# A change to a kernel

A Trainium2 kernel in raw Bass. Each change is traced through the code before it is run; then its result is given, and at the end why.

## The inputs

From the reference program:

~~~python
kernel_name = 'mk_sandwich_d1_jaxref_r8_31ab17'
~~~

The reference program's inputs, by name, type and shape:

~~~text
L0_attn_x: float32 [8, 256, 256]
L0_attn_w_qkv: float32 [3072, 256]
L0_attn_w_o: float32 [256, 2048]
L0_attn_qn_g: float32 [128]
L0_attn_qn_b: float32 [128]
L0_attn_kn_g: float32 [128]
L0_attn_kn_b: float32 [128]
L0_ffn_gate_w: float32 [8, 256]
L0_ffn_w_gate: float32 [8, 256, 176]
L0_ffn_w_up: float32 [8, 256, 176]
L0_ffn_w_down: float32 [8, 176, 256]
L0_ffn_shgate_w: float32 [256]
L0_ffn_shw_gate: float32 [256, 352]
L0_ffn_shw_up: float32 [256, 352]
L0_ffn_shw_down: float32 [352, 256]
~~~

## The kernel

This version passes the check below. Parts that the changes do not touch are left out, as marked.

~~~python
from contextlib import ExitStack
import concourse.bass as bass
from concourse import mybir
ALU = mybir.AluOpType
ACT = mybir.ActivationFunctionType
AXX = mybir.AxisListType.X
F32 = mybir.dt.float32
F32R = mybir.dt.float32r
NB = 8
S = 256
HID = 256
H = 16
HKV = 4
D = 128
NE = 8
# ... lines 16 to 21 left out
NG = NB * HKV
NU = 2 * NG
NHEAD = NB * H
# ... lines 25 to 27 left out
TOPK = 2
NTOK = NB * S
NLIST = NE * NTOK
NRT = (TOPK * NTOK - NE) // 128 + NE
NBEHIND = NRT - TOPK * NTOK // 128
NROW = NLIST + 128 * NBEHIND
RW = HID + 4
TOK2, SLOT1, WDIFF, WSEC = range(HID, RW)
NSH = 2 * HE
SHUP = 2 * NSH
NKT = 3
SWN = 2 * SHUP + NKT * HID
SWPART = [(0, SHUP), (SHUP, 2 * SHUP), (2 * SHUP, SWN)]
HA, HP = 128, 256
EA = 2 * NSH
EB = EA + HID
EH = EB + HID
ELO = EH
# ... lines 46 to 53 stand in the diff
ITEM.update({R0 + j: ("R", j) for j in range(NRT)})
# ... lines 55 to 72 stand in the diff
LATE = LS + 6
STEPS = NHEAD + LATE + 2
QFIRST = 6
MEAN = {(2, 0): 2, (2, 1): 3, (3, 0): 6, (3, 1): 7}
CENTRE = {(2, 0): 4, (2, 1): 4, (3, 0): 8, (3, 1): 8}
HI = {(2, 0): 4, (2, 1): 5, (3, 0): 8, (3, 1): 9}
LO = {(2, 0): 5, (2, 1): 6, (3, 0): 9, (3, 1): 10}
WOS = [5, 6, 7, 8, 9, 10, 11, 12]
ZERO = 16
SWHI = [120, 121, 131]
PARTS = [(0, 512, 0, 4), (512, 768, 4, 5)]
ROUNDS = [(0, 3), (3, 2)]
def is_head(s, lag):
    return 0 <= s - LS - lag < NHEAD
def span(t):
    return slice(128 * t, 128 * t + 128 * (t + 1))
def program(nc, x_d, wqkv_d, wo_d, gb_d, sw_d, ew_d, cs_d, const_d, route_d, spare_d, out_d):
    with ExitStack() as ctx:
# ... lines 91 to 96 left out
        def f(ap):
            return ap.bitcast(F32)
# ... lines 99 to 103 left out
        W = sb("W", [128, 32256], F32R)
# ... lines 105 to 138 left out
        pQ = pb("pQ", 1024)
# ... lines 140 to 142 left out
        pA = pb("pA", 512)
# ... lines 144 to 159 left out
        ew_raw = [part(ropes, z * EH, EH) for z in range(3)]
# ... lines 161 to 167 left out
        for c, (a, b) in enumerate(CHUNKS):
# ... lines 169 to 189 left out
        EAT = 2 * SWN
        ew = [part(W, EAT + x * EW, EW) for x in range(NE)]
# ... lines 192 to 198 left out
        ractb = [part(ropes, YRING * HID + i * HP, HP) for i in range(2)]
        yl = [part(stage, 0, 1024), part(stage, 1024, 1024), part(ropes, 0, 1024), part(ropes, 1024, 1024),
              part(ropes, 2048, 1024), part(ropes, 3648, 1024), part(stage, 2048, 1024), part(stage, 3072, 1024)]
        yl = [y.rearrange("p (t c) -> p t c", t=2) for y in yl]
        oh = sb("oh", [128, NT, NE], F32R)
        csum = sb("csum", [128, len(CHUNKS), NE], F32R)
        uptri = sb("uptri", [128, 128], F32R)
        one = sb("one", [128, 2], F32R)
        ones = one[:, 0:1].to_broadcast([128, 128])
        rw = sb("rw", [128, 2, 2, NR], F32R)
        slots = sb("slots", [128, TOPK, NT], mybir.dt.uint32)
        st2 = sb("st2", [128, 2, 6])
        mv2 = sb("mv2", [128, 4, 2, 2])
        lr2 = sb("lr2", [128, 4, 2])
        nb2 = sb("nb2", [128, 4, 2])
        pX2 = [pQ[:, 512 * z:512 * z + 256] for z in range(2)]
        pR = [pQ[:, 512 * z:512 * z + NSH] for z in range(2)]
# ... lines 216 to 222 stand in the diff
        pU = pS[0][:, 0:NSH]
        pAT = pP[:, 0:384]
        pD = pO[:, 0:256]
        pRT = pA[:, 0:256]
        pY = pS[1][:, 0:256]
        s_dx = [sem(f"s_dx{b}") for b in range(NB // 2 + 1)]
        s_dwq = [sem(f"s_dwq{i}") for i in range(5)]
        s_dconst, s_dtab = sem("s_dconst"), sem("s_dtab")
        s_dwo = [sem("s_dwo0"), sem("s_dwo1")]
        s_dsw, s_droute, s_zeroed = sem("s_dsw"), sem("s_droute"), sem("s_zeroed")
        s_dew = [sem(f"s_dew{z}") for z in range(2)]
        s_scat = sem("s_scat")
        s_dxg = [sem(f"s_dxg{z}") for z in range(4)]
        s_dys = [sem(f"s_dys{z}") for z in range(YRING)]
        s_dyl = [sem(f"s_dyl{p}") for p in range(NPAIR)]
        s_out = sem("s_out")
        s_ln1T, s_qkT, s_pT, s_ln2T, s_hU, s_xT, s_uT, s_rT = (
# ... lines 240 to 244 left out
        s_wmean_a, s_wqhi, s_spread, s_wohi, s_swhi, s_ewhi = (
            sem(n) for n in ("s_wmean_a", "s_wqhi", "s_spread", "s_wohi", "s_swhi", "s_ewhi"))
# ... lines 247 to 255 left out
        s_t2, s_v, s_qT, s_masked, s_max, s_rinv, s_PT, s_aT, s_wo = (
            sem(n) for n in ("s_t2", "s_v", "s_qT", "s_masked", "s_max", "s_rinv", "s_PT", "s_aT", "s_wo"))
# ... lines 258 to 260 left out
        s_ones, s_route, s_oh, s_csum, s_gap, s_chain, s_placed, s_slots, s_list = (
            sem(n) for n in ("s_ones", "s_route", "s_oh", "s_csum", "s_gap", "s_chain", "s_placed", "s_slots",
                             "s_list"))
        s_logit, s_ewlo_d, s_ewhalf, s_uact, s_ulo, s_xlo, s_ract, s_rlo = (
            sem(n) for n in ("s_logit", "s_ewlo_d", "s_ewhalf", "s_uact", "s_ulo", "s_xlo", "s_ract", "s_rlo"))
# ... lines 266 to 269 left out
        s_add, s_mul, s_rope, s_swlo, s_ewlo_p, s_shalf, s_zrow, s_weq, s_wsel, s_ysum = (
            sem(n) for n in ("s_add", "s_mul", "s_rope", "s_swlo", "s_ewlo_p", "s_shalf", "s_zrow", "s_weq",
# ... lines 272 to 278 left out
        def wait_ewlo(e, x):
            low_d = sorted(ELO_D.values())
            if x in low_d:
                e.wait_ge(s_ewlo_d, low_d.index(x) + 1)
            else:
                e.wait_ge(s_ewlo_p, [y for y in range(NE) if y not in low_d].index(x) + 1)
        def wait_place(e, x):
            if x < 3:
                e.wait_ge(s_qkv, 4 * NG)
            elif x < 7:
                e.wait_ge(s_oproj, (NHEAD - 12, NHEAD - 4, NHEAD, NHEAD)[x - 3])
            else:
                e.wait_ge(s_pv, NHEAD // 2)
# ... lines 292 to 297 left out
        def _(e):
# ... lines 299 to 321 left out
            for y in range(5):
                r = slice(y * NROW // 640, (y + 1) * NROW // 640)
# ... lines 324 to 328 left out
            def load_ew(x):
                if x >= 2:
                    e.wait_ge(s_dew[x % 2], 16 * (x // 2))
                if x < 3:
                    e.wait_ge(s_rope, NU)
                else:
                    wait_ewlo(e, x - 3)
                    e.wait_ge(s_ewhalf, x - 2)
                e.dma_start(ew_raw[x % 3], ew_d[:, x * EH:(x + 1) * EH]).then_inc(s_dew[x % 2], 16)
# ... lines 338 to 364 left out
        def _(e):
# ... lines 366 to 370 left out
            def ln1_T(b):
# ... lines 372 to 376 left out
                else:
                    e.wait_ge(s_aT, 8 * (b - 1))
                for kk in range(2):
                    for t in range(2):
                        p = e.transpose(pA[:, kk * 256 + t * 128:kk * 256 + t * 128 + 128],
                                        hrow[:, t, kk * 128:kk * 128 + 128], ident)
                p.then_inc(s_ln1T, 1)
            def qkv(u, y):
# ... lines 385 to 389 left out
                if u > 0 and y == 0:
                    e.wait_ge(s_t2, 2 * u - 1)
                if u > 0 and y == 1:
                    e.wait_ge(s_v, u)
                for kk in range(2):
# ... lines 395 to 398 left out
                    p = mm3(pQ[:, c0:c1], [hT[:, b % 2, i, kk, t * 128:t * 128 + 128] for i in range(2)],
# ... lines 400 to 432 left out
            def pv(i):
                G = i // 2
                out = pA[:, :].rearrange("p (j c) -> p j c", j=2)
                e.wait_ge(s_PT, 2 * i + 2)
                if i % 2 == 0:
                    e.wait_ge(s_v, 2 * G + 2)
                if i > 0:
                    e.wait_ge(s_aT, i)
# ... lines 441 to 446 left out
                if 2 * i + 13 == 119:
                    e.wait_ge(s_placed, 1)
# ... lines 449 to 451 left out
            def out_proj(n):
                b, h = divmod(n, H)
                if n % 2 == 0:
                    e.wait_ge(s_aT, n // 2 + 1)
                if b == 0:
                    e.wait_ge(s_wo, h // 2 + 1)
                elif h == 0:
                    e.wait_ge(s_osb, b)
                for t in range(2):
                    c = 256 * (n % 2) + 128 * t
                    p = mm3(pO[:, 256 * t:256 * t + 256], [aT[:, y, c:c + 128] for y in range(2)],
                            [WO[:, y, h, :] for y in range(2)], h == 0 and t == 0, t == 1)
                p.then_inc(s_oproj, 1)
            def ln2_T(b):
                e.wait_ge(s_h2row, 2 * b + 2)
                if b == NB - 2:
                    e.wait_ge(s_t2, 2 * NU)
# ... lines 469 to 474 stand in the diff
                                        rows[:, 2 * b + t, kk * 128:kk * 128 + 128], ident)
                p.then_inc(s_ln2T, 1)
            def logits(b):
                e.wait_ge(s_h2, b + 1)
                if b != NB - 2:
                    e.wait_ge(s_aT, min(15 + 8 * b, NHEAD // 2))
                if b == 0:
                    e.wait_ge(s_ones, 4)
                left = hT[:, (b + 1) % 2, :, :, :]
                for t in range(2):
                    for kk in range(2):
                        at = slice(t * 128, t * 128 + 128)
                        e.matmul(pL[b][:, t, :], left[:, 0, kk, at], rw[:, kk, :, :].rearrange("p i r -> p (i r)"),
                                 start=kk == 0, stop=False, skip_group_check=True)
                        p = e.matmul(pL[b][:, t, 0:NR], left[:, 1, kk, at], rw[:, kk, 0, :], start=False,
                                     stop=kk == 1, skip_group_check=True)
                p.then_inc(s_logits, 1)
            def u_rows(m):
# ... lines 493 to 499 stand in the diff
                    e.wait_ge(s_hUlo, m - 1)
                e.wait_ge(s_h2row, m + 1)
                for kk in range(2):
                    p = e.transpose(pX2[m % 2][:, kk * 128:kk * 128 + 128], rows[:, m, kk * 128:kk * 128 + 128], ident)
                p.then_inc(s_hU, 1)
            def u_gate(m):
                if m == 0:
                    e.wait_ge(s_swlo, len(SWHI))
                    e.wait_ge(s_qT, 2 * NU)
                elif m == UFIRST:
                    e.wait_ge(s_xlo, NRT)
                else:
                    e.wait_ge(s_usilu, m)
                e.wait_ge(s_hUlo, m + 1)
                for kk in range(2):
                    p = mm3(pG, [h2T[m][:, i, kk, :] for i in range(2)], [gate_w(i, kk) for i in range(2)], kk == 0,
                            kk == 1)
                p.then_inc(s_ugate, 1)
            def u_up(m):
                if m == 0:
                    e.wait_ge(s_max, NHEAD)
# ... lines 521 to 526 left out
            def u_T(m):
                e.wait_ge(s_uact, m + 1)
                if m == 0:
                    e.wait_ge(s_PT, NHEAD)
                else:
                    e.wait_ge(s_ulo, m)
                for k in range(NKT):
                    p = e.transpose(pAT[:, k * 128:k * 128 + 128], actb[m % 2][:, k * 128:k * 128 + 128], ident)
                p.then_inc(s_uT, 1)
            def u_down(m):
                e.wait_ge(s_ulo, m + 1)
                if m == 0:
                    e.wait_ge(s_osb, NB)
                else:
                    e.wait_ge(s_shared, m)
                for k in range(NKT):
                    p = mm3(pD, [aTs[m % 2][:, i, k * 128:k * 128 + 128] for i in range(2)],
                            [shdown_w(i, k) for i in range(2)], k == 0, k == NKT - 1)
                p.then_inc(s_udown, 1)
            def places(c):
                a, b = CHUNKS[c]
# ... lines 548 to 558 stand in the diff
                p = e.matmul(out, uptri[:, :], oh[:, a:b, :], start=True, stop=False,
                             skip_group_check=True)
                if c > 0:
                    p = e.matmul(out, ones,
                                 csum[:, c - 1:c, :].to_broadcast([128, b - a, NE]), start=False, stop=False,
                                 skip_group_check=True)
                for t in range(b - a - 1):
                    p = e.matmul(out[:, t + 1:b - a, :], ones,
                                 oh[:, a + t:a + t + 1, :].to_broadcast([128, b - a - 1 - t, NE]), start=False,
                                 stop=t == b - a - 2, skip_group_check=True)
                p.then_inc(s_pos, 1)
            def counts():
                e.wait_ge(s_csum, len(CHUNKS))
                e.matmul(pCnt, ones, csum[:, LASTC, :], start=True, stop=True, skip_group_check=True).then_inc(s_cnt, 1)
            place_of = {}
            def expert_place(j):
                place_of[j] = e.value_load(rlist[0:1, 1, j:j + 1], min_val=EAT, max_val=EAT + (NE - 1) * EW)
            def expert(j, at, n):
                return W[:, bass.ds(place_of[j], EW)][:, at:at + n]
            def x_T(j):
                e.wait_ge(s_dxg[j % 4], 16 * (j // 4 + 1))
                if j == 0:
                    e.wait_ge(s_usilu, UFIRST)
                else:
                    e.wait_ge(s_xlo, j)
                for kk in range(2):
                    p = e.transpose(pX[:, kk * 128:kk * 128 + 128], xg[j % XRING][:, kk * 128:kk * 128 + 128], ident)
                p.then_inc(s_xT, 1)
# ... lines 587 to 593 stand in the diff
                e.wait_ge(s_xlo, j + 1)
                if j < 2:
                    e.wait_ge(s_hUlo, UFIRST)
                else:
                    e.wait_ge(s_ract, j - 1)
                for kk in range(2):
                    p = mm3(pR[j % 2], [xT[j % 2][:, i, kk, :] for i in range(2)],
                            [expert(j, i * ELO + kk * NSH, NSH) for i in range(2)], kk == 0, kk == 1)
                p.then_inc(s_rup, 1)
                if j + 1 < NRT:
                    expert_place(j + 1)
            def r_T(j):
                e.wait_ge(s_ract, j + 1)
                if j == 0:
                    e.wait_ge(s_aT, NHEAD // 2)
                else:
                    e.wait_ge(s_rlo, j)
                for k in range(2):
                    p = e.transpose(pRT[:, k * 128:k * 128 + 128], ractb[j % 2][:, k * 128:k * 128 + 128], ident)
                p.then_inc(s_rT, 1)
            def r_down(j):
                e.wait_ge(s_rlo, j + 1)
                if j >= 1:
                    e.wait_ge(s_y, j)
                hi, lo = (aTr[j % 2][:, i, :] for i in range(2))
                mm3(pY, (hi[:, 0:128], lo[:, 0:128]), [expert(j, at, HID) for at in (EA, ELO + EA)], True, False)
                for i, a in enumerate((hi, lo)):
                    p = e.matmul(pY, a[:, 128:256], expert(j, EB, HID), start=False, stop=i == 1, skip_group_check=True)
                p.then_inc(s_rdown, 1)
            def ffn(q):
                kind, i = item(q)
                before, h = item(q - 1)
                before2, g = item(q - 2)
# ... lines 627 to 632 stand in the diff
                    u_rows(0)
                if kind == "U" and i == UFIRST:
                    u_rows(UFIRST)
                if kind != "R" and before == "R":
                    r_T(h)
                if kind == "U":
                    u_gate(i)
                if kind != "R" and before == "R":
                    r_down(h)
                if kind == "U" and after == "U":
                    u_rows(i + 1)
                if before2 == "U":
                    u_down(g)
                if before == "U":
# ... lines 647 to 656 stand in the diff
                    x_T(k)
                if kind == "R":
                    r_up(i)
                    if before == "R":
                        r_T(h)
                    if before2 == "R":
                        r_down(g)
            ln1_T(0)
            for s in range(STEPS):
                n = s - LS
                tu, tr = divmod(s - 5, 2)
                if s < QFIRST:
                    qkv(s // 2, s % 2)
                if 0 <= tu < NU:
                    qk_T(tu, tr)
                if is_head(s, 0):
                    scores(n)
                if QFIRST <= s < 2 * NU:
# ... lines 675 to 692 left out
                if s in COUNT and s < U0:
                    places(COUNT[s])
# ... lines 695 to 698 left out
        def _(e):
# ... lines 700 to 715 left out
            def ln1_hi(b):
# ... lines 717 to 721 left out
                e.activation(hT[:, b % 2, 0, :, :], pA[:, :].rearrange("p (k c) -> p k c", k=2),
                             ACT.Copy).then_inc(s_hThi, 1)
            def rope(u, y):
# ... lines 725 to 730 left out
                if y == 1:
                    e.activation(vh[:, G % 4, t, 0, :], pQ[:, QKW:GW], ACT.Copy)
                for h in range(h0, h1):
                    a = e.activation(t2[:, z, h * D:h * D + D], pQ[:, h * D:h * D + D], ACT.Square,
# ... lines 735 to 758 left out
            def pv_hi(i):
# ... lines 760 to 762 left out
                e.activation(aT[:, 0, :], pA[:, :], ACT.Copy).then_inc(s_aThi, 1)
# ... lines 764 to 777 left out
            def ew_hi(x):
                e.wait_ge(s_dew[x % 2], 16 * (x // 2 + 1))
                wait_place(e, x)
                e.activation(ew[x][:, 0:EH], ew_raw[x % 3][:, 0:EH], ACT.Copy).then_inc(s_ewhi, 1)
# ... lines 782 to 797 left out
            def u_rows_hi(m):
# ... lines 799 to 801 left out
                else:
                    e.wait_ge(s_score, NHEAD)
                e.activation(h2T[m][:, 0, :, :], pX2[m % 2].rearrange("p (k c) -> p k c", k=2),
                             ACT.Copy).then_inc(s_hUhi, 1)
            def choice(c):
                a, b = CHUNKS[c]
                e.wait_ge(s_gap, c + 1)
                e.activation(rows[:, a:b, WDIFF:WDIFF + 1].rearrange("p t c -> p (t c)"), gap[c], ACT.Tanh,
                             scale=0.5).then_inc(s_wdiff, 1)
# ... lines 811 to 814 left out
            def u_silu(m):
                e.wait_ge(s_ugate, m + 1)
                if m == UFIRST:
# ... lines 818 to 826 left out
            def u_out(m):
                e.wait_ge(s_udown, m + 1)
                if m == 0:
                    e.wait_ge(s_qkT, 2 * NU)
# ... lines 831 to 842 left out
            def r_silu(j):
# ... lines 844 to 846 left out
                else:
                    e.wait_ge(s_uact, UFIRST)
# ... lines 849 to 854 left out
            def r_out(j):
                e.wait_ge(s_rdown, j + 1)
                e.wait_ge(s_wsel, j // 4 + 1)
                if j >= YRING:
                    e.wait_ge(*ys_done(j - YRING))
                e.activation(yb[j % YRING], pY, ACT.Copy, scale=wsel[:, j % 16:j % 16 + 1]).then_inc(s_y, 1)
            def last_apply(p):
                e.wait_ge(s_nb2, NB + p // 2 + 1)
                for t in range(2):
                    a = e.activation(yl[p][:, t, 0:HID], yl[p][:, t, 0:HID], ACT.Identity, bias=nb2[:, p % 4, t:t + 1],
                                     scale=lr2[:, p % 4, t:t + 1])
                a.then_inc(s_fapp, 1)
            def ffn(q):
                kind, i = item(q)
                before, h = item(q - 1)
                before2, g = item(q - 2)
                after, k = item(q + 1)
# ... lines 872 to 879 stand in the diff
                    u_rows_hi(0)
                if kind != "R" and before == "R":
                    r_out(f3)
                    r_out(g)
                if kind == "U" and i == UFIRST:
                    u_rows_hi(i)
                if kind != "R" and before == "R":
                    r_hi(h)
                if kind == "U":
                    u_silu(i)
                if kind != "R" and before == "R":
                    r_out(h)
                if kind == "U" and after == "U":
                    u_rows_hi(i + 1)
                if before2 == "U":
                    u_out(g)
                if before == "U":
                    u_hi(h)
                if q == TLAST:
                    logit_lo(NB - 1)
                if after == "R":
                    x_hi(k)
                if kind == "R":
                    if before3 == "R":
                        r_out(f3)
# ... lines 905 to 911 stand in the diff
                if q in EHI:
                    ew_hi(EHI[q])
                if q - 1 in PAIR and PAIR[q - 1] % 2 == 1:
                    last_apply(PAIR[q - 1] - 1)
                    last_apply(PAIR[q - 1])
            wq_mean(0, 1)
            wq_hi(0, 0)
            wq_hi(0, 1)
            ln1_hi(0)
            wq_mean(1, 0)
            wq_mean(1, 1)
            spread(0, "A")
            spread(0, "C")
            for s in range(STEPS):
                n = s - LS
                tu, tr = divmod(s - 5, 2)
                if QFIRST <= s <= 2 * NU:
# ... lines 929 to 946 left out
                if 0 <= tu < NU:
# ... lines 948 to 980 left out
        def _(e):
# ... lines 982 to 990 left out
            def ln1_apply(b):
# ... lines 992 to 994 left out
                for t in range(2):
                    a = e.tensor_scalar(hrow[:, t, :], X[:, 2 * b + t, :], mv[:, t, 0:1], lr[:, t:t + 1], ALU.subtract,
                                        ALU.mult)
                a.then_inc(s_hrow, 1)
            def ln1_lo(b):
                e.wait_ge(s_hThi, b + 1)
                e.tensor_tensor(hT[:, b % 2, 1, :, :], pA[:, :].rearrange("p (k c) -> p k c", k=2),
                                f(hT[:, b % 2, 0, :, :]), ALU.subtract).then_inc(s_hT, 1)
# ... lines 1003 to 1009 left out
            def wq_centre(g, kk):
# ... lines 1011 to 1015 left out
                e.tensor_tensor(qk, qk, wmean[:, g, 5 * kk:5 * kk + 5].unsqueeze(2).to_broadcast([128, 5, D]),
                                ALU.subtract).then_inc(s_wcen, 1)
            def wq_lo(g, kk):
                e.wait_ge(s_wqhi, 2 * g + kk + 1)
                e.tensor_tensor(WQ[:, g, 1, kk, :], raw_q[g][:, kk, :], f(WQ[:, g, 0, kk, :]),
                                ALU.subtract).then_inc(s_wqlo_d, 1)
# ... lines 1022 to 1040 left out
            def rope(u, y):
# ... lines 1042 to 1047 left out
                e.tensor_tensor(t1[:, z3, h0 * D:h1 * D], pQ[:, h0 * D:h1 * D],
                                TA[:, t, h0:h1, :].rearrange("p h d -> p (h d)"), ALU.mult)
                src = pQ[:, h0 * D:h1 * D].rearrange("p (h s d) -> p h s d", s=2, d=64)
                dst = t2[:, z, h0 * D:h1 * D].rearrange("p (h s d) -> p h s d", s=2, d=64)
                tab = TC[:, t, h0:h1, :].rearrange("p h (s d) -> p h s d", s=2)
                e.tensor_tensor(dst, src[:, :, ::-1, :], tab, ALU.mult).then_inc(s_t2, 1)
                if y == 1:
                    e.tensor_tensor(vh[:, G % 4, t, 1, :], pQ[:, QKW:GW], f(vh[:, G % 4, t, 0, :]),
                                    ALU.subtract).then_inc(s_v, 1)
            def qT_lo(u, r):
# ... lines 1058 to 1061 left out
                e.tensor_tensor(dst[1], pT[:, 0:n * 128].rearrange("p (h c) -> p h c", h=n), f(dst[0]),
                                ALU.subtract).then_inc(s_qT, 1)
# ... lines 1064 to 1077 left out
            def probs_lo(n):
                e.wait_ge(s_PThi, n + 1)
                e.tensor_tensor(PT[:, 1, n % 2, :], pP[:, 0:384], f(PT[:, 0, n % 2, :]),
                                ALU.subtract).then_inc(s_PT, 1)
            def pv_lo(i):
                e.wait_ge(s_aThi, i + 1)
                e.tensor_tensor(aT[:, 1, :], pA[:, :], f(aT[:, 0, :]), ALU.subtract).then_inc(s_aT, 1)
            def wo_lo(i):
                e.wait_ge(s_wohi, i + 1)
                e.tensor_tensor(WO[:, 1, 2 * i:2 * i + 2, :], wo_raw[i], f(WO[:, 0, 2 * i:2 * i + 2, :]),
                                ALU.subtract).then_inc(s_wo, 1)
# ... lines 1089 to 1097 left out
            def out_scale(b):
                e.wait_ge(s_olr, b + 1)
                for t in range(2):
                    a = e.tensor_scalar(osb[:, t, :], osb[:, t, :], mv[:, 2 + t, 0:1], lr[:, 2 + t:3 + t], ALU.subtract,
                                        ALU.mult)
                a.then_inc(s_oscale, 1)
            def out_add(b):
                e.wait_ge(s_oscale, b + 1)
                e.tensor_tensor(X[:, 2 * b:2 * b + 2, :], X[:, 2 * b:2 * b + 2, :], osb[:, :, :], ALU.add).then_inc(s_res, 1)
            def router_constants():
                e.wait_ge(s_droute, 16)
                e.tensor_scalar(one[:, :], uptri_raw[:, 0:2], 0.0, 1.0, ALU.mult, ALU.add).then_inc(s_ones, 1)
                e.wait_ge(s_ones, 1)
                e.tensor_copy(uptri[:, :], uptri_raw).then_inc(s_ones, 1)
                e.tensor_copy(rw[:, :, 0, :], rw_raw).then_inc(s_ones, 1)
                e.wait_ge(s_ones, 3)
                e.tensor_tensor(rw[:, :, 1, :], rw_raw, f(rw[:, :, 0, :]), ALU.subtract).then_inc(s_ones, 1)
            def ew_lo(x):
                e.wait_ge(s_ewhi, x + 1)
                e.tensor_tensor(ew[x][:, ELO:EW], ew_raw[x % 3][:, 0:EB], f(ew[x][:, 0:EB]),
                                ALU.subtract).then_inc(s_ewlo_d, 1)
            def ew_half(x):
                b = slice(EB, EH)
                e.wait_ge(s_ewhi, x + 1)
                e.tensor_tensor(ew[x][64:128, b], ew_raw[x % 3][64:128, b], f(ew[x][64:128, b]),
                                ALU.subtract).then_inc(s_ewhalf, 1)
            def shared_half(k, a, b):
                e.wait_ge(s_sgate, k + 1)
                e.tensor_scalar(sgate[:, a:b], sgate[:, a:b], 0.5, 0.5, ALU.mult, ALU.add).then_inc(s_shalf, 1)
            def pads():
                e.wait_ge(s_swlo, len(SWHI))
                for z in range(2):
                    e.memset(actb[z][:, NSH:384], 0.0)
            def norm_aggr(k):
                e.wait_ge(s_bn2, k + 1)
                if 4 <= k < NB + 4:
                    e.wait_ge(s_nb2, k - 3)
                elif k >= 4:
                    e.wait_ge(s_nb2, NB + (k - NB - 4) // 2 + 1)
                for t in range(2):
                    a = e.bn_aggr(mv2[:, k % 4, t, :], st2[:, t, :])
                a.then_inc(s_aggr2, 1)
            def ln2_stats(b):
                e.wait_ge(s_res, b + 1)
                if b >= 1:
                    e.wait_ge(s_aggr2, b)
# ... lines 1144 to 1147 left out
            def ln2_lo(b):
                e.wait_ge(s_h2hi, b + 1)
                e.tensor_tensor(hT[:, (b + 1) % 2, 1, :, :], pB[b].rearrange("p (k c) -> p k c", k=2),
                                f(hT[:, (b + 1) % 2, 0, :, :]), ALU.subtract).then_inc(s_h2, 1)
# ... lines 1152 to 1155 left out
            def u_rows_lo(m):
                e.wait_ge(s_hUhi, m + 1)
                e.tensor_tensor(h2T[m][:, 1, :, :], pX2[m % 2].rearrange("p (k c) -> p k c", k=2),
                                f(h2T[m][:, 0, :, :]), ALU.subtract).then_inc(s_hUlo, 1)
# ... lines 1160 to 1165 left out
            def u_lo(m):
                e.wait_ge(s_uhi, m + 1)
                e.tensor_tensor(aTs[m % 2][:, 1, :], pAT, f(aTs[m % 2][:, 0, :]), ALU.subtract).then_inc(s_ulo, 1)
            def to_all(c, v):
                a, b = CHUNKS[c]
                return v.unsqueeze(2).to_broadcast([128, b - a, NE])
            def route_max(c, y):
                a, b = CHUNKS[c]
                src = (L[:, a:b, 0:NE], lw[c])[y]
                at = 9 * c + 5 * y
                if y == 0:
                    e.wait_ge(s_logit, b // 2)
                    if c == 1:
                        e.wait_ge(s_rope, NU)
                        e.wait_ge(s_qkT, 2 * NU)
# ... lines 1181 to 1187 left out
            def route_first(c, y):
                a, b = CHUNKS[c]
# ... lines 1190 to 1199 left out
            def route_next(c):
                a, b = CHUNKS[c]
# ... lines 1202 to 1204 left out
            def route_gap(c):
                a, b = CHUNKS[c]
                e.tensor_tensor(gap[c], m12[c][:, 0, :], m12[c][:, 1, :], ALU.subtract).then_inc(s_gap, 1)
                e.wait_ge(s_chain, 5 * c + 2)
                e.tensor_tensor(oh[:, a:b, :], oh12[c][:, 0, :, :], oh12[c][:, 1, :, :], ALU.add).then_inc(s_oh, 1)
            def route_count(c):
                a, b = CHUNKS[c]
# ... lines 1212 to 1228 left out
            def ends(c, col):
                a, b = CHUNKS[c]
                return rows[:, a:b, col:col + 1].rearrange("p t c -> p (t c)")
            def place_read(c):
                a, b = CHUNKS[c]
                e.wait_ge(s_pos, c + 1)
                if c == LASTC:
                    e.wait_ge(s_cnt, 1)
                e.tensor_tensor(place[c], pPos[c], ebase.unsqueeze(1).to_broadcast([128, b - a, NE]),
                                ALU.add).then_inc(s_placed, 1)
            def place_own(c):
                a, b = CHUNKS[c]
                e.wait_ge(s_placed, c + 1)
# ... lines 1242 to 1245 left out
            def place_ends(c):
                a, b = CHUNKS[c]
# ... lines 1248 to 1252 left out
            def tile_ends():
                k = 5 * len(CHUNKS)
# ... lines 1255 to 1262 left out
            def tile_list():
                k = 5 * len(CHUNKS)
                e.wait_ge(s_chain, k + 4)
                e.tensor_tensor(cum39, end8.unsqueeze(1).to_broadcast([128, NRT, NE]),
                                jrow.unsqueeze(2).to_broadcast([128, NRT, NE]), ALU.is_le).then_inc(s_chain, 1)
                e.wait_ge(s_chain, k + 5)
                e.tensor_reduce(ej, cum39, AXX, ALU.add).then_inc(s_chain, 1)
                e.wait_ge(s_chain, k + 6)
                e.tensor_scalar(wj, ej, float(NE - 1), float(EW), ALU.min, ALU.mult).then_inc(s_chain, 1)
                e.tensor_tensor(cum39, cum39, n8.unsqueeze(1).to_broadcast([128, NRT, NE]), ALU.mult).then_inc(s_chain, 1)
                e.wait_ge(s_chain, k + 8)
                e.tensor_scalar(rlist[:, 1, :], wj, float(EAT), None, ALU.add)
                e.tensor_reduce(bj, cum39, AXX, ALU.add).then_inc(s_chain, 1)
                e.wait_ge(s_chain, k + 9)
                e.scalar_tensor_tensor(bj, bj, -128.0, jrow, ALU.mult, ALU.add).then_inc(s_chain, 1)
                e.wait_ge(s_chain, k + 10)
                e.scalar_tensor_tensor(own, ej, float(NTOK), bj, ALU.mult, ALU.add).then_inc(s_chain, 1)
                e.wait_ge(s_chain, k + 11)
                e.tensor_copy(rlist[:, 0, :], own).then_inc(s_list, 1)
            def x_lo(j):
                e.wait_ge(s_xhi, j + 1)
                e.tensor_tensor(xT[j % 2][:, 1, :, :], pX.rearrange("p (k c) -> p k c", k=2),
                                f(xT[j % 2][:, 0, :, :]), ALU.subtract).then_inc(s_xlo, 1)
# ... lines 1286 to 1296 left out
            def r_lo(j):
                e.wait_ge(s_rhi, j + 1)
                e.tensor_tensor(aTr[j % 2][:, 1, :], pRT, f(aTr[j % 2][:, 0, :]), ALU.subtract).then_inc(s_rlo, 1)
# ... lines 1300 to 1313 left out
            def ffn(q):
# ... lines 1315 to 1319 left out
                if q == TLAST:
                    ln2_lo(NB - 1)
                if q == U0:
                    u_rows_lo(0)
                if kind == "U" and i == UFIRST:
# ... lines 1325 to 1331 left out
                if q == TLAST:
# ... lines 1333 to 1354 left out
                    route_max(0, 1)
                if q == 113:
                    route_first(0, 1)
                if q == 114:
                    route_hot(0, 1)
                if q == 115:
                    route_gap(0)
                if q == 116:
                    route_count(0)
                if q == 120:
                    place_own(0)
                if q == 122:
                    place_ends(0)
                if q == S6 + 10:
                    route_first_choice(1)
                if q == S6 + 11:
                    route_second_choice(1)
# ... lines 1372 to 1402 stand in the diff
                    last_add(PAIR[q - 2] - 1)
                    last_add(PAIR[q - 2])
            ln1_stats(0)
            wq_mean00()
            wq_centre(0, 0)
            ln1_apply(0)
            wq_centre(0, 1)
            ln1_lo(0)
            wq_lo(0, 1)
            table0("A")
            table0("C")
            wq_centre(1, 0)
            wq_centre(1, 1)
            table0("B")
            for s in range(STEPS):
                n = s - LS
                tu, tr = divmod(s - 5, 2)
# ... lines 1420 to 1440 left out
                if 0 <= tu < NU:
                    qT_lo(tu, tr)
                if QFIRST <= s <= 2 * NU:
# ... lines 1444 to 1474 left out
        def _(e):
# ... lines 1476 to 1482 left out
            def rope(u):
# ... lines 1484 to 1487 left out
                e.wait_ge(s_t2, 2 * u + 2)
# ... lines 1489 to 1504 left out
            def ln1_apply(b):
                e.wait_ge(s_lr, b + 1)
                e.wait_ge(s_ln1T, b)
                for t in range(2):
                    a = e.tensor_scalar(hrow[:, t, :], X[:, 2 * b + t, :], mv[:, t, 0:1], lr[:, t:t + 1], ALU.subtract,
                                        ALU.mult)
                a.then_inc(s_hrow, 1)
            def out_scale(b):
                e.wait_ge(s_olr, b + 1)
                for t in range(2):
                    a = e.tensor_scalar(osb[:, t, :], osb[:, t, :], mv[:, 2 + t, 0:1], lr[:, 2 + t:3 + t], ALU.subtract,
# ... lines 1516 to 1532 left out
            def last_root(g):
# ... lines 1534 to 1537 left out
                z = slice(2 * (g % 2), 2 * (g % 2) + 2)
# ... lines 1539 to 1541 left out
                e.wait_ge(s_var2, NB + g + 1)
                e.tensor_tensor(lr2[:, z, :], lr2[:, z, :], half[:, 0:4].rearrange("p (a b) -> p a b", a=2),
                                ALU.pow).then_inc(s_lr2, 1)
                e.wait_ge(s_lr2, NB + g + 1)
                e.tensor_tensor(nb2[:, z, :], nb2[:, z, :], lr2[:, z, :], ALU.mult).then_inc(s_nb2, 1)
            def row_tokens(a, b):
                return e.tensor_copy(rows[:, a:b, TOK2:TOK2 + 1].rearrange("p t c -> p (t c)"), tok2[:, a:b])
            def row_ends():
                e.wait_ge(s_wqlo_d, 7)
                e.wait_ge(s_wqlo_p, 1)
                e.wait_ge(s_droute, 16)
                row_tokens(0, 14)
                e.memset(zrow, 0.0).then_inc(s_zrow, 1)
            def sw_lo(i):
                e.wait_ge(s_swhi, i + 1)
                a, b = SWPART[i]
                e.tensor_tensor(sw[1][:, a:b], sw_raw[i], f(sw[0][:, a:b]), ALU.subtract).then_inc(s_swlo, 1)
            def ew_lo(x):
                e.wait_ge(s_ewhi, x + 1)
                e.tensor_tensor(ew[x][:, ELO:EW], ew_raw[x % 3][:, 0:EB], f(ew[x][:, 0:EB]),
                                ALU.subtract).then_inc(s_ewlo_p, 1)
            def scatter(c, m, k):
                e.wait_ge(s_slots, c + 1)
                e.wait_ge(s_zrow, 1 if c < LASTC else 2)
                e.wait_ge(s_zeroed, 96)
                e.wait_ge(s_h2row, m + 1)
                e.indirect_dma_start(xs_d[:, :], bass.IndirectOffsetOnAxis(ap=slots[:, k, m:m + 1], axis=0),
                                     rows[:, m, :], None).then_inc(s_scat, 16)
            def scatter_all(c, a, b):
                for m in range(a, b):
                    for k in range(TOPK):
                        scatter(c, m, k)
            def r_select(g):
                a, b = 4 * g, min(4 * g + 4, NRT)
                n, z, y = b - a, a % XRING, a % 16
                def ends(col):
                    return xgs[:, z:z + n, col:col + 1].rearrange("p t c -> p (t c)")
                for j in range(a, b):
                    e.wait_ge(s_dxg[j % 4], 16 * (j // 4 + 1))
                    if j >= 16:
                        e.wait_ge(*ys_done(j - 16))
                e.tensor_tensor(weq[:, 0:n], ends(SLOT1), own[:, a:b], ALU.subtract).then_inc(s_weq, 1)
# ... lines 1584 to 1588 left out
                e.tensor_tensor(wsel[:, y:y + n], weq[:, 4:4 + n], ends(WSEC), ALU.add)
                e.tensor_tensor(weq[:, 0:n], weq[:, 0:n], ends(TOK2), ALU.add).then_inc(s_weq, 1)
                e.wait_ge(s_weq, 4 * g + 4)
                e.tensor_copy(dst[:, y:y + n], weq[:, 0:n]).then_inc(s_wsel, 1)
            def r_out(j):
                e.wait_ge(s_y, j + 1)
                e.indirect_dma_start(ys_d[:, :], bass.IndirectOffsetOnAxis(ap=dst[:, j % 16:j % 16 + 1], axis=0),
                                     yb[j % YRING], None).then_inc(s_dys[j % YRING], 16)
            def last_ysum(p):
                e.wait_ge(s_dyl[p], 16)
                e.tensor_tensor(yl[p][:, :, 0:HID], yl[p][:, :, 0:HID], yl[p][:, :, HID:2 * HID],
                                ALU.add).then_inc(s_ysum, 1)
            def ffn(q):
                kind, i = item(q)
                before3, f3 = item(q - 3)
                if q == 129:
                    scatter_all(0, 0, 2)
                    ln2_root(NB - 2)
                    scatter_all(0, 2, 6)
                    sw_lo(2)
                    ew_lo(0)
# ... lines 1610 to 1625 stand in the diff
                    r_out(f3)
                if q == U1:
                    r_out(NRT - 3)
                    r_out(NRT - 2)
                    r_out(NRT - 1)
                if kind == "R" and i % 4 == 3 and i + 1 < NRT:
                    r_select((i + 1) // 4)
                if q + 1 in PAIR:
                    last_ysum(PAIR[q + 1])
                if q in PAIR and PAIR[q] % 2 == 1:
                    last_root(PAIR[q] // 2)
            e.memset(half[:, :], -0.5).then_inc(s_half, 1)
            e.wait_ge(s_half, 1)
            ln1_root(0)
            e.wait_ge(s_dtab, 32)
            e.tensor_scalar(gb[:, 2:4, :], gb[:, 2:4, :], float(D) ** -0.5, None, ALU.mult).then_inc(s_gain, 1)
            e.wait_ge(s_wqhi, 1)
            e.tensor_tensor(WQ[:, 0, 1, 0, :], raw_q[0][:, 0, :], f(WQ[:, 0, 0, 0, :]),
                            ALU.subtract).then_inc(s_wqlo_p, 1)
# ... lines 1645 to 1651 left out
            for s in range(STEPS):
                if 0 < s < QFIRST and (s - 1) % 2 == 1:
                    rope((s - 1) // 2)
                if QFIRST <= s <= 2 * NU and (s - 1) % 2 == 1:
# ... lines 1656 to 1676 left out
def kernel(**inputs):
# ... lines 1678 to 1714 left out
    for at in (0, 64):
        down[at:at + HE - HA, :, 1] = a["ffn_w_down"][:, HA:].transpose(1, 0, 2)
    ew = np.concatenate([up, down.reshape(128, NE, 2 * HID)], axis=2).reshape(128, NE * EH)
# ... lines 1718 to 1728 left out
    arrays = {
        "x": x, "wqkv": wqkv, "wo": wo, "gb": gb, "sw": sw, "ew": ew, "cs": cs,
# ... lines 1731 to 1740 left out
~~~

## The check

Each version is built for the chip and then run in the instruction-level simulator with its race detector on. The run must end, and the outputs must be finite and agree with the reference within bounds. A version can fail by a data race, a semaphore race, a deadlock, NaN or inf, wrong values, a read of memory that it has not written, or a refusal by the build. The simulator fills memory that was never written with NaN and refuses most reads of bytes that still belong to an earlier tile.

## Change 1, to the kernel above

~~~diff
--- before.py
+++ after.py
@@ -46,8 +46,8 @@
 EW = EH + EB
 XRING = 8
 YRING = 4
-U0 = 142
-UFIRST = 10
+U0 = 139
+UFIRST = 11
 R0 = U0 + UFIRST
 U1 = R0 + NRT
 ITEM = {U0 + m: ("U", m) for m in range(UFIRST)}
@@ -55,18 +55,18 @@
 ITEM.update({U1 + m - UFIRST: ("U", m) for m in range(UFIRST, NT)})
 CHUNKS = [(0, 10), (10, 14), (14, 16)]
 LASTC = len(CHUNKS) - 1
-TLAST = U0 + 3
-COUNT = {118: 0, 138: 1, TLAST + 2: 2}
-PLACE = {119: 0, 139: 1, TLAST + 2: 2}
+TLAST = U0 + 5
+COUNT = {118: 0, 142: 1, TLAST + 1: 2}
+PLACE = {119: 0, 142: 1, TLAST + 1: 2}
 COUNT_PV = [(s - 12) // 2 for s in COUNT]
 S6 = 125
 CHUNK_OF = {m: c for c, (a, b) in enumerate(CHUNKS) for m in range(a, b)}
 NPAIR = NT // 2
 PAIR = {U1 + 3 + p: p for p in range(NPAIR)}
 SEND = U1 + 3 + NPAIR + 4
-EHI = {133: 0, 136: 1, 140: 2, 142: 3, 143: 4, 145: 5, 146: 6, 148: 7}
-ELO_D = {141: 2, 143: 3, 144: 4, 148: 5}
-EHALF = {134: 0, 137: 1, 141: 2, 143: 3, 144: 4, 147: 5, 148: 6, 149: 7}
+EHI = {133: 0, 136: 1, 138: 2, 140: 3, 142: 4, 144: 5, 146: 6, 148: 7}
+ELO_D = {143: 4, 147: 5, 148: 6, 149: 7}
+EHALF = {137: 0, 140: 1, 142: 2, 143: 3, 145: 4, 147: 5, 148: 6, 149: 7}
 def item(q):
     return ITEM.get(q, ("", 0))
 LS = 8
@@ -216,7 +216,7 @@
         pB = [pA[:, 0:512]] * (NB - 2) + [pQ[:, 0:512], pA[:, 0:512]]
         pL = [p[:, 0:4 * NR].rearrange("p (t r) -> p t r", t=2) for p in pB]
         pPos = [p[:, 0:8 * (b - a)].rearrange("p (t e) -> p t e", t=b - a)
-                for p, (a, b) in zip((pA, pQ[:, 512:1024], pA), CHUNKS)]
+                for (a, b) in CHUNKS for p in (pA,)]
         pCnt = pA[:, 480:488]
         pG = pT[:, 0:NSH]
         pX = pT[:, 0:256]
@@ -469,6 +469,8 @@
                     e.wait_ge(s_v, NU)
                 else:
                     e.wait_ge(s_aT, min(14 + 8 * b, NHEAD // 2))
+                if b == NB - 1:
+                    e.wait_ge(s_placed, 2)
                 for kk in range(2):
                     for t in range(2):
                         p = e.transpose(pB[b][:, kk * 256 + t * 128:kk * 256 + t * 128 + 128],
@@ -493,7 +495,8 @@
                 if m == 0:
                     e.wait_ge(s_logit, NB - 1)
                 elif m == 1:
-                    e.wait_ge(s_placed, 2)
+                    e.wait_ge(s_t2, 2 * NU)
+                    e.wait_ge(s_v, NU)
                 elif m == UFIRST:
                     e.wait_ge(s_ract, NRT)
                 else:
@@ -548,11 +551,7 @@
                 e.wait_ge(s_oh, c + 1)
                 if c > 0:
                     e.wait_ge(s_csum, c)
-                if c == 1:
-                    e.wait_ge(s_t2, 2 * NU)
-                    e.wait_ge(s_v, NU)
-                else:
-                    e.wait_ge(s_aT, min(COUNT_PV[c], NHEAD // 2))
+                e.wait_ge(s_aT, min(COUNT_PV[c], NHEAD // 2))
                 if c == LASTC:
                     e.wait_ge(s_logit, NB)
                 out = pPos[c]
@@ -587,7 +586,7 @@
             def r_up(j):
                 if j == 0:
                     e.wait_ge(s_list, 1)
-                    for x in (5, 7):
+                    for x in (3, 7):
                         wait_ewlo(e, x)
                     e.wait_ge(s_ewhalf, NE)
                     expert_place(0)
@@ -627,6 +626,8 @@
                 after, k = item(q + 1)
                 if q == TLAST:
                     ln2_T(NB - 1)
+                if q in COUNT and COUNT[q] == 1:
+                    places(1)
                 if kind != "R" and before2 == "R" and before == "R":
                     r_down(g)
                 if q == U0 - 1:
@@ -647,10 +648,9 @@
                     u_T(h)
                 if q == TLAST:
                     logits(NB - 1)
-                if q in COUNT and q >= U0:
-                    places(COUNT[q])
-                    if COUNT[q] == LASTC:
-                        counts()
+                if q in COUNT and COUNT[q] == LASTC:
+                    places(LASTC)
+                    counts()
                 if kind == "U":
                     u_up(i)
                 if after == "R":
@@ -872,8 +872,10 @@
                 before3, f3 = item(q - 3)
                 if q == TLAST - 1:
                     ln2_apply(NB - 1)
-                if q == U0 - 3:
+                if q == 137:
                     shared_gate(0, 14)
+                if q == TLAST + 1:
+                    choice(LASTC)
                 if q == TLAST:
                     ln2_hi(NB - 1)
                 if q == U0:
@@ -905,7 +907,7 @@
                     r_silu(i)
                     if before == "R":
                         r_hi(h)
-                if q in PLACE:
+                if q in PLACE and PLACE[q] < LASTC:
                     choice(PLACE[q])
                 if q == TLAST + 2:
                     shared_gate(14, NT)
@@ -1372,31 +1374,31 @@
                 if q == S6 + 12:
                     route_gap(1)
                     route_count(1)
-                if q == 139:
+                if q == 138:
+                    shared_half(0, 0, 14)
+                    pads()
+                if q == 142:
                     place_read(1)
                     place_own(1)
                     place_ends(1)
-                if q == U0 - 2:
-                    shared_half(0, 0, 14)
-                if q == TLAST + 1:
+                if q == TLAST:
                     route_first_choice(2)
                     route_second_choice(2)
                     route_gap(2)
                     route_count(2)
-                if q == TLAST + 2:
+                if q == TLAST + 1:
                     place_read(2)
                     place_own(2)
                     place_ends(2)
                     tile_ends()
+                if q == TLAST + 2:
+                    tile_list()
                 if q == TLAST + 3:
-                    tile_list()
                     shared_half(1, 14, NT)
                 if q in ELO_D:
                     ew_lo(ELO_D[q])
                 if q in EHALF:
                     ew_half(EHALF[q])
-                if q == U0 - 1:
-                    pads()
                 if q in PAIR:
                     last_sum(PAIR[q])
                 if q - 2 in PAIR and PAIR[q - 2] % 2 == 1:
@@ -1610,16 +1612,15 @@
                     scatter_all(0, 6, 8)
                     row_tokens(14, 16).then_inc(s_zrow, 1)
                     ew_lo(1)
-                if q == U0 - 1:
+                    scatter_all(0, 8, 10)
+                    ew_lo(2)
+                if q == 142:
                     out_root(NB - 1)
-                    scatter_all(0, 8, 9)
+                    ew_lo(3)
                     ln2_root(NB - 1)
-                    scatter_all(0, 9, 10)
                     scatter_all(1, 10, 14)
-                    ew_lo(6)
-                if q == TLAST + 2:
+                if q == TLAST + 1:
                     scatter_all(2, 14, 16)
-                    ew_lo(7)
                 if kind == "R" and i == 0:
                     r_select(0)
                 if kind == "R" and before3 == "R":
~~~

### Trace

1. Hunks in order.
- Constants: U0 142→139, UFIRST 10→11, so R0 152→150 and U1 191→189 (NRT=39).
- TLAST 145→144; COUNT {118:0,142:1,145:2}; PLACE likewise; new EHI, ELO_D, EHALF.
- `pPos`: all three chunks now in pA; chunk 1 leaves pQ[:, 512:1024].
- `ln2_T(7)`: added wait `s_placed` 2.
- `u_rows(1)`: `s_placed` 2 replaced by `s_t2` 128 and `s_v` 64.
- `places`: the c==1 branch goes; all chunks wait `s_aT`.
- `r_up(0)`: `wait_ewlo` on (3, 7) in place of (5, 7).
- PE `ffn`: `places(1)` early at 142; `places(2)`, `counts()` at 145.
- Scalar: `shared_gate(0,14)` at 137; `choice(2)` at the head of 145, `choice(1)` at 142.
- Vector: `shared_half`/`pads` at 138; place(1) at 142; route(2) at 144; place(2) and `tile_ends` at 145; `tile_list` at 146.
- Pool: `scatter_all(0,8,10)` and `ew_lo(2)` join the q==129 block; q==142 has `out_root(7)`, `ew_lo(3)`, `ln2_root(7)`, `scatter_all(1,10,14)`; 145 has `scatter_all(2,14,16)`.

2. Shape of the new `pPos`. `for (a, b) in CHUNKS for p in (pA,)` gives three views: pA[:, 0:80], [0:32], [0:16], each within 512 fp32. `pCnt` at 480:488 is disjoint from them. Legal.

3. Does `places(1)` overwrite live data in pA? COUNT_PV is [53, 65, 66], so the wait is `s_aT` ≥ min(65, 64) = 64: every `pv_lo` has read pA. Logits of b ≤ 5 also used pA; `s_oh` ≥ 2 comes after `route_max(1, 0)`, which waits `s_logit` 14//2 = 7. Chunk 0 was read before, because `pv(53)` waits `s_placed` 1 ahead of it on the same PE queue. The PE write finds the bank free of readers.

4. Next write of pA: `ln2_T(7)` at q=144, with `s_aT` 64 and `s_placed` 2. `place_read(1)` increments `s_placed` to 2 at vector 142. Then `logits(7)` waits `s_h2` 8, `places(2)` waits `s_logit` 8, and `r_T(0)` writes pRT=pA having only `s_aT` 64 and `s_ract` 1. Is `place_read(2)` done by then? `r_up(0)`, earlier on PE, waits `s_list` 1, whose increment follows `place_read(2)`, with its `s_cnt` wait, in the vector program and through the `s_chain` waits. Closed.

5. pQ second bank. `u_rows(1)` writes pQ[:, 512:768]; its earlier users are now only the qkv outputs. `s_t2` 128 and `s_v` 64 are the same two waits the removed branch of `places` had. `u_rows(0)` keeps `s_logit` 7 for pQ[:, 0:512], which held pB[6]. Closed.

6. Parity with UFIRST=11. `u_rows(10)` uses bank 0 and `r_up(0)` uses bank 0; `r_up(j<2)` waits `s_hUlo` 11. After the R items, `u_rows(11)` waits `s_ract` 39, covering both banks. `u_rows(12)` waits `s_hUlo` 11 and follows it on the in-order PE. `x_T(0)` into pX=pT waits `s_usilu` 11. All move with the constant.

7. Expert weights. Vector low parts are [4,5,6,7] and Pool [0,1,2,3], each issued in rising order, so `wait_ewlo` index+1 is right. (3, 7) are the last of each list, so both waits cover all eight. `s_ewhalf` rises 0..7 in EHALF order.
Slot reuse: load 3 needs ewlo(0) and half(0) at 137, used by `ew_hi(3)` at 140. Load 4 needs ewlo(1) and half(1) at 140, used at 142. Load 5 needs ewlo(2) and half(2) at 142, used at 144. Load 6 needs ewlo(3) from Pool at 142 and half(3) at 143, used at 146. Load 7 needs ewlo(4) at 143 and half(4) at 145, used at 148. Each producer is at an earlier q than its consumer. `s_ewhi` also precedes: x=4 is 142 against 143; x=7 is 148 against 149.

8. Placement: `ew_hi(3)` at 140 waits `s_oproj` 116, x=4 at 142 waits 124, x=5 at 144 waits 128. The waits guard the bytes whatever the step; they only need PE to get there.

9. Pool now sits in the 129 block until `ew_hi(2)` at 138. Does anybody need Pool before that? `ew_hi(0..2)` need loads that wait only `s_rope` 64 and the earlier DMA, not Pool's low parts. `scatter_all(0,8,10)` needs `s_slots` 1 (vector 122) and `s_h2row` 10, i.e. batch 4. The printed consumers of Pool are `s_swlo`, issued earlier in the block, and `ln2_root(6)`, also earlier. No cycle found.

10. `u_down(0)` moves to q=141 and waits `s_osb` 8, which needs `out_proj(127)`. Is that issued before? LATE = 14 suggests head 127 at 141; `pv(63)` is at 2·63+13 = 139. The loop lines that call `out_proj`, the pO copy and `ffn` are left out. Scalar's `u_out(0)` at 141 waits `s_udown` 1, so the pO copy must precede it on its engine. The schedule fits only if the copy comes in step 141 before `ffn`; nothing printed contradicts it. This is a deadlock risk, not a finding.

11. Tail of batch 7: scalar `ln2_apply(7)` at 143, after Pool `ln2_root(7)` from 142. `ln2_stats(7)` on vector must be issued before vector blocks on `u_lo(3)` at 143, whose `u_hi(3)` follows `ln2_apply` on scalar. That call is also left out. The Pool order is `out_root`, `ew_lo(3)` (`s_ewhi` 4, scalar 140), `ln2_root`, then scatter: no wait on anything later.

12. Vector 142: `place_read(1)` waits `s_pos` 2; PE issues `places(1)` ahead of `u_gate(3)`, with `s_oh` 2 from 137 and `s_csum` 1 from 116. `choice(1)` on scalar at 142 comes after `u_hi(2)`; that waits for `u_T(2)`, which the vector U work feeds. The q==142 block stands after the U entries in vector `ffn`, so no cycle shows.
At 144: `ln2_T` → `ln2_hi` → `ln2_lo` (head of vector 144) → `logits` → `logit_lo` → `s_logit` 8 → route(2). At 145 `choice(2)` waits only `s_gap` 3 from 144, and is first. PE `places(2)` and `counts` need `s_oh` 3 and `s_csum` 3 from 144.
Chunk order of `s_chain` is unchanged: route 1, place 1, route 2, place 2, `tile_ends`, `tile_list`.

13. `pads` at 138 writes `actb[z][:, NSH:384]` after `s_swlo` 3 (SWHI ends at 131). The wait, not the step, guards the bytes; where `actb` lies is left out. `shared_half(0)` waits `s_sgate` 1 from scalar 137, over batches ≤ 6, whose logits route(1) already needs at 135.

14. PSUM for the earlier U items: `u_gate(0)` waits `s_qT` 128, `u_up(0)` waits `s_max` 128, `u_T(0)` waits `s_PT` 128 (needed by `pv(63)` at 139, so issued before 140), `u_down(0)` waits `s_osb` 8. TensorE runs matmuls in program order, and the Trainium skill's PSUM page asks for a guard by bank; each bank has one.

15. Weighing: no race, bank conflict or miscounted semaphore appears. What remains is a deadlock if the unseen steps for `out_proj(127)`, its copy or `ln2_stats(7)` come after the moved U items. The riskiest new access, `places(1)` in pA, is closed by `s_aT` 64 before it and `s_placed` 2 in `ln2_T(7)` after it. The forecast is a pass, with deadlock the main alternative.

Verdict before the run: it passes the check (chance of passing: 71 in 100).

### Result

The version passed the check.

## Why change 1 passed

A near version failed with a data race:

~~~text
RaceCondition: Serialization hazard (Pool instruction with Q7 core 4 reading SBUF partitions 64-79 then Pool instruction with Q7 core 0 reading SBUF partitions 64-79): the earlier instruction completes at semaphore $119 >= 192 and engine Pool has only waited for $119 >= 0 when the current instruction issues; two Q7 cores both reading, or both writing, the same 16 SBUF partitions at the same time can corrupt data and hang the Pool engine (seen on trn2 hardware). Make the Pool engine wait for the earlier instruction's completion before it issues the current one.
Earlier instruction:
[cut]
~~~

From that version to this one (the hunks that bear on the fault; one other is left out):

~~~diff
--- before.py
+++ after.py
@@ -65,6 +65,7 @@
 PAIR = {U1 + 3 + p: p for p in range(NPAIR)}
 SEND = U1 + 3 + NPAIR + 4
-EHI = {133: 0, 136: 1, 138: 2, 140: 3, 142: 4, 144: 5, 146: 6, 147: 7}
-ELO_D = {147: 5, 148: 6, 149: 7}
+EHI = {133: 0, 136: 1, 138: 2, 140: 3, 142: 4, 144: 5, 146: 6, 148: 7}
+ELO_D = {143: 4, 147: 5, 148: 6, 149: 7}
+EHALF = {137: 0, 140: 1, 142: 2, 143: 3, 145: 4, 147: 5, 148: 6, 149: 7}
 def item(q):
     return ITEM.get(q, ("", 0))
@@ -1118,4 +1119,9 @@
                 e.tensor_tensor(ew[x][:, ELO:EW], ew_raw[x % 3][:, 0:EB], f(ew[x][:, 0:EB]),
                                 ALU.subtract).then_inc(s_ewlo_d, 1)
+            def ew_half(x):
+                b = slice(EB, EH)
+                e.wait_ge(s_ewhi, x + 1)
+                e.tensor_tensor(ew[x][64:128, b], ew_raw[x % 3][64:128, b], f(ew[x][64:128, b]),
+                                ALU.subtract).then_inc(s_ewhalf, 1)
             def shared_half(k, a, b):
                 e.wait_ge(s_sgate, k + 1)
@@ -1392,4 +1398,6 @@
                 if q in ELO_D:
                     ew_lo(ELO_D[q])
+                if q in EHALF:
+                    ew_half(EHALF[q])
                 if q in PAIR:
                     last_sum(PAIR[q])
@@ -1555,12 +1563,4 @@
                 e.tensor_tensor(ew[x][:, ELO:EW], ew_raw[x % 3][:, 0:EB], f(ew[x][:, 0:EB]),
                                 ALU.subtract).then_inc(s_ewlo_p, 1)
-            def ew_half(x):
-                b = slice(EB, EH)
-                e.wait_ge(s_ewhi, x + 1)
-                if x not in ELO_D.values():
-                    e.wait_ge(s_ewlo_p, x + 1)
-                e.tensor_tensor(ew[x][64:128, b], ew_raw[x % 3][64:128, b], f(ew[x][64:128, b]),
-                                ALU.subtract).then_inc(s_ewhalf, 1)
-                e.wait_ge(s_ewhalf, x + 1)
             def scatter(c, m, k):
                 e.wait_ge(s_slots, c + 1)
@@ -1610,25 +1610,16 @@
                     sw_lo(2)
                     ew_lo(0)
-                    ew_half(0)
                     scatter_all(0, 6, 8)
                     row_tokens(14, 16).then_inc(s_zrow, 1)
                     ew_lo(1)
-                    ew_half(1)
                     scatter_all(0, 8, 10)
                     ew_lo(2)
-                    ew_half(2)
                 if q == 142:
                     out_root(NB - 1)
                     ew_lo(3)
-                    ew_half(3)
                     ln2_root(NB - 1)
-                    ew_lo(4)
-                    ew_half(4)
                     scatter_all(1, 10, 14)
                 if q == TLAST + 1:
                     scatter_all(2, 14, 16)
-                    ew_half(5)
-                    ew_half(6)
-                    ew_half(7)
                 if kind == "R" and i == 0:
                     r_select(0)
~~~

The version holds because no printed Pool compute instruction names a start partition other than 0, and `ew_half`, whose operands are `ew[x][64:128, b]` and `ew_raw[x % 3][64:128, b]`, runs on the Vector engine, driven by `if q in EHALF`. That engine has no Q7 cores to overlap.

In the near version `ew_half` ran on Pool. With an operand that starts at partition 64, core 0 reads partitions 64-79. An earlier instruction that starts at 0 has core 4 read them. The message gives the earlier one a completion of `$119 >= 192`. Likely `$119` is `s_scat`: `scatter_all(0, 0, 2)` and `scatter_all(0, 2, 6)` issue 12 scatters, and 12 × 16 = 192. The later one is then likely `ew_half(0)`, called after `ew_lo(0)`. Its waits were `s_ewhi` and `s_ewlo_p`, and its trailing `s_ewhalf` wait came after it. None named the scatter, which fits "only waited for $119 >= 0".

The deciding rule, that two cores must not read the same 16 partitions at once unless Pool has waited, comes from the message. The Trainium skill's GPSIMD page adds that consecutive Pool instructions are no barrier between cores.

The moved `ew_lo(2)` and `scatter_all(0, 8, 10)` keep the shared start, so each core stays on its own partitions.

The trace in hindsight. The forecast was right. Steps 3 to 5 settled the moved `places(1)`: 64 for `s_aT` before it, and `s_placed` 2 before `ln2_T(7)`. Step 7 settled the order of the expert slots. 

Step 9 looked at the Pool queue only for deadlock. No step asked which engine runs the `[64:128]` operands or which Q7 core serves them, so the near version's hazard went unexamined.

Steps 10 and 11 rested on left-out calls, of `out_proj(127)`, its copy and `ln2_stats(7)`; step 12 on partly hidden vector order; step 13 on the unseen place of `actb`. The pass settles the deadlock doubts of steps 10 and 11 in the simulator. On a chip: not run.

To carry over. When work is moved or retimed among Pool instructions and DMAs, compare the start partitions of neighbours: an operand starting at 64 beside one starting at 0 needs a wait on the earlier one's completion, a scatter's semaphore included, or another engine.
